# GNN kernel: deeper gather ring over the start-up buffers, node features and residual re-read from DRAM, shared arrival semaphores

A Trainium2 kernel in raw Bass, reviewed for correctness before it was run.

## The reference

~~~python
import numpy as np
import jax
import jax.numpy as jnp
def _softmax(x, axis=-1):
    return jax.nn.softmax(x, axis=axis)
def _gelu(x):
    return jax.nn.gelu(x, approximate=True)
def _silu(x):
    return jax.nn.silu(x)
def _sigmoid(x):
    return jax.nn.sigmoid(x)
def _layernorm(x, axis=-1, eps=1e-05):
    m = jnp.mean(x, axis=axis, keepdims=True)
    v = jnp.var(x, axis=axis, keepdims=True)
    return (x - m) / jnp.sqrt(v + eps)
def _scatter_add(tgt, idx, src, axis=0):
    return tgt.at[idx].add(src)
def _segment_sum(src, seg, n):
    return jax.ops.segment_sum(src, seg, n)
kernel_name = 'mk_gnn_preln_d1_gnn_r8_e49cb8'
def setup_inputs(seed: int=0):
    np.random.seed(seed)
    _w = jnp.asarray
    def _rec_inputs():
        import jax
        import jax.numpy as jnp
        _gk = jax.random.key(seed)
        x = -0.0003713 + 1 * jax.random.normal(jax.random.fold_in(_gk, 1), (6250, 256), jnp.float32)
        src = jax.random.randint(jax.random.fold_in(_gk, 2), (100000,), 0, 6250, jnp.int32)
        dst = jax.random.randint(jax.random.fold_in(_gk, 3), (100000,), 0, 6250, jnp.int32)
        _o = jnp.argsort(dst, stable=True)
        src = src[_o]
        dst = dst[_o]
        return (x, src, dst)
    x, src, dst = _rec_inputs()
    def _L0_gnn_setup():
        import jax, jax.numpy as jnp
        import numpy as np
        N = 6250
        E = 100000
        C = 256
        NOUT = 64
        NL = 4
        def _glorot(key, shape):
            fan_in, fan_out = (shape[-2], shape[-1])
            lim = np.sqrt(6.0 / (fan_in + fan_out)).astype(np.float32)
            return jax.random.uniform(key, shape, jnp.float32, -lim, lim)
        key = jax.random.key(seed)
        ks = jax.random.split(key, 16)
        inp = {'x': jax.random.normal(ks[0], (N, C), jnp.float32), 'src': jax.random.randint(ks[1], (E,), 0, N, jnp.int32), 'dst': jax.random.randint(ks[2], (E,), 0, N, jnp.int32), 'W1s': _glorot(ks[3], (NL - 1, C, C)), 'b1s': jax.random.normal(ks[4], (NL - 1, C), jnp.float32) * 0.01, 'W2s': _glorot(ks[5], (NL - 1, C, C)), 'b2s': jax.random.normal(ks[6], (NL - 1, C), jnp.float32) * 0.01, 'W3s': _glorot(ks[7], (NL - 1, C, C)), 'b3s': jax.random.normal(ks[8], (NL - 1, C), jnp.float32) * 0.01, 'cW1': _glorot(ks[9], (C, C)), 'cb1': jax.random.normal(ks[10], (C,), jnp.float32) * 0.01, 'cW2': _glorot(ks[11], (C, NOUT)), 'cb2': jax.random.normal(ks[12], (NOUT,), jnp.float32) * 0.01, 'cW3': _glorot(ks[13], (NOUT, C)), 'cb3': jax.random.normal(ks[14], (C,), jnp.float32) * 0.01}
        return inp
    _L0_gnn_all = _L0_gnn_setup()
    _L0_gnn_in = {k: v for k, v in _L0_gnn_all.items() if k in ('W1s', 'b1s', 'W2s', 'b2s', 'W3s', 'b3s', 'cW1', 'cb1', 'cW2', 'cb2', 'cW3', 'cb3')}
    del _L0_gnn_all
    return {'x': x, 'src': src, 'dst': dst, 'L0_gnn_W1s': _L0_gnn_in['W1s'], 'L0_gnn_b1s': _L0_gnn_in['b1s'], 'L0_gnn_W2s': _L0_gnn_in['W2s'], 'L0_gnn_b2s': _L0_gnn_in['b2s'], 'L0_gnn_W3s': _L0_gnn_in['W3s'], 'L0_gnn_b3s': _L0_gnn_in['b3s'], 'L0_gnn_cW1': _L0_gnn_in['cW1'], 'L0_gnn_cb1': _L0_gnn_in['cb1'], 'L0_gnn_cW2': _L0_gnn_in['cW2'], 'L0_gnn_cb2': _L0_gnn_in['cb2'], 'L0_gnn_cW3': _L0_gnn_in['cW3'], 'L0_gnn_cb3': _L0_gnn_in['cb3']}
def reference(x, src, dst, L0_gnn_W1s, L0_gnn_b1s, L0_gnn_W2s, L0_gnn_b2s, L0_gnn_W3s, L0_gnn_b3s, L0_gnn_cW1, L0_gnn_cb1, L0_gnn_cW2, L0_gnn_cb2, L0_gnn_cW3, L0_gnn_cb3):
    import jax
    import jax.numpy as jnp
    def _L0_gnn_ref(x, src, dst, W1s, b1s, W2s, b2s, W3s, b3s, cW1, cb1, cW2, cb2, cW3, cb3):
        import jax, jax.numpy as jnp
        import numpy as np
        N = 6250
        E = 100000
        C = 256
        NOUT = 64
        NL = 4
        def _glorot(key, shape):
            fan_in, fan_out = (shape[-2], shape[-1])
            lim = np.sqrt(6.0 / (fan_in + fan_out)).astype(np.float32)
            return jax.random.uniform(key, shape, jnp.float32, -lim, lim)
        def agg(h):
            return jax.ops.segment_sum(h[src], dst, num_segments=N)
        for l in range(NL - 1):
            h = x + agg(x)
            h = jax.nn.relu(h @ W1s[l] + b1s[l])
            h = jax.nn.relu(h @ W2s[l] + b2s[l])
            x = h @ W3s[l] + b3s[l]
        h = x + agg(x)
        h = jax.nn.relu(h @ cW1 + cb1)
        h = jax.nn.relu(h @ cW2 + cb2)
        return h @ cW3 + cb3
    h = jnp.maximum(_layernorm(x, axis=-1), 0.0)
    x = x + _L0_gnn_ref(h, src, dst, L0_gnn_W1s, L0_gnn_b1s, L0_gnn_W2s, L0_gnn_b2s, L0_gnn_W3s, L0_gnn_b3s, L0_gnn_cW1, L0_gnn_cb1, L0_gnn_cW2, L0_gnn_cb2, L0_gnn_cW3, L0_gnn_cb3)
    return x
_drawn_inputs = setup_inputs
def setup_inputs(seed=0):
    import zlib
    import numpy as np
    out = dict(_drawn_inputs(seed))
    spreads = {}
    factors = {'x': 36.531,
     'L0_gnn_b1s': 64.0,
     'L0_gnn_b2s': 39.015,
     'L0_gnn_b3s': 29.823,
     'L0_gnn_cb1': 200.0,
     'L0_gnn_cb2': 200.0,
     'L0_gnn_cb3': 200.0}
    for name, (base, spread) in spreads.items():
        noise = np.random.default_rng([zlib.crc32(name.encode()), seed]).standard_normal(out[name].shape)
        drawn = base * np.exp(spread * noise) if base else spread * noise
        out[name] = jnp.asarray(drawn.astype(out[name].dtype))
    for name, factor in factors.items():
        out[name] = (out[name] * factor).astype(out[name].dtype)
    return out
~~~

## The kernel before

This version passed the check below.

~~~python
from contextlib import ExitStack, contextmanager
import concourse.bass as bass
from concourse import mybir
ALU = mybir.AluOpType
ACT = mybir.ActivationFunctionType
AX = mybir.AxisListType
F32 = mybir.dt.float32
BF16 = mybir.dt.bfloat16
I32 = mybir.dt.int32
U32 = mybir.dt.uint32
P = 128
EPS = 1e-5
def gnn(nc, x, src_cols, src_tail, dst_cols, dst_tail, dst, W1s, b1s, W2s, b2s, W3s, b3s,
        cW1, cb1, cW2, cb2, cW3, cb3, out):
    N, C = x.shape
    E = dst.shape[0]
    NL = W1s.shape[0]
    MID = cW2.shape[1]
    KC = C // P
    ND = -(-N // P)
    NLAST = N - (ND - 1) * P
    NROW = ND * P
    ET = -(-E // P)
    EFULL = E // P
    ETAIL = E - EFULL * P
    BLK = 4
    EB = -(-E // (BLK * P))
    BFULL = E // (BLK * P)
    BTAIL = E - BFULL * BLK * P
    RING = 16
    RINGB = RING // BLK
    HALF = RING // 2
    STEPS = -(-ET // RING)
    SWEEP = STEPS * RING
    SEL = 4
    PARTS = 3
    PW = PARTS * C
    GRP = 7
    NG = ND // GRP
    EC = -(-EB // P)
    BIG = 16384.0
    assert NG * GRP == ND and C == 256 and ETAIL > 0 and BTAIL > 0 and EFULL + 1 == ET and EB * BLK == SWEEP and MID <= P
    tables = [nc.dram_tensor(f"nodes{layer}", (NROW, PW), BF16, kind="Internal").ap() for layer in range(NL + 1)]
    with ExitStack() as ctx:
        def sb(name, shape, dt):
            return ctx.enter_context(nc.sbuf_tensor(name, shape, dt))
        def ps(name, shape):
            return ctx.enter_context(nc.psum_tensor(name, shape, F32))
        def sem(name):
            return ctx.enter_context(nc.semaphore(name))
        xin = sb("xin", [P, ND, C], F32)
        parts = sb("parts", [P, ND, PW], BF16)
        pool_words = sb("pool_words", [P, RING * PW // 2], F32)
        ring = pool_words[:, :].bitcast(BF16).rearrange("p (r c) -> p r c", r=RING)
        select = sb("select", [P, SEL, BLK, P], BF16)
        src_i = sb("src_i", [P, SWEEP], I32)
        dst_i = sb("dst_i", [P, SWEEP], I32)
        dst_f = sb("dst_f", [P, SWEEP], F32)
        staged = sb("staged", [P, RING], I32)
        dst_rows = sb("dst_rows", [P, EC, BLK * P], I32)
        tile_min = sb("tile_min", [P, EC], F32)
        tile_max = sb("tile_max", [P, EC], F32)
        tile_no = sb("tile_no", [P, EC], F32)
        tile_key = sb("tile_key", [P, 2, EC], F32)
        node_lo = sb("node_lo", [P, ND], F32)
        node_hi = sb("node_hi", [P, ND], F32)
        neg_base = sb("neg_base", [P, ND], F32)
        cand = sb("cand", [P, 2, ND, EC], F32)
        bound = sb("bound", [P, 2, ND], F32)
        bcol = sb("bcol", [ND, 2], F32)
        row = sb("row", [1, 8, ND + 1], F32)
        flag = sb("flag", [1, 8], F32)
        walk_f = sb("walk_f", [1, ND + 1, 8], F32)
        walk = sb("walk", [1, (ND + 1) * 8], I32)
        lane = sb("lane", [P, P], F32)
        part_no = sb("part_no", [P, 1], F32)
        ident = sb("ident", [P, P], F32)
        ident_bf = sb("ident_bf", [P, P], BF16)
        eps = sb("eps", [P, 1], F32)
        stats = sb("stats", [P, GRP, 6], F32)
        moments = sb("moments", [P, NG, GRP, 2], F32)
        std = sb("std", [P, NG, GRP], F32)
        rstd = sb("rstd", [P, NG, GRP], F32)
        z = pool_words[:, 0:2 * GRP * C].rearrange("p (b t c) -> p b t c", b=2, t=GRP)
        w1 = sb("w1", [P, NL, KC, C], F32)
        w2 = sb("w2", [P, NL, KC, C], F32)
        w3 = sb("w3", [P, NL, KC, C], F32)
        c1 = sb("c1", [P, KC, C], F32)
        c2 = sb("c2", [P, KC, MID], F32)
        c3 = sb("c3", [MID, C], F32)
        bias1 = sb("bias1", [P, (NL + 1) * KC], F32)
        bias2 = sb("bias2", [P, (NL + 1) * KC], F32)
        bias3 = sb("bias3", [P, NL + 1, C], F32)
        agg = sb("agg", [P, 2 * C], F32)
        aggT = sb("aggT", [P, KC, P], F32)
        h1 = sb("h1", [P, KC, P], F32)
        h2 = sb("h2", [P, KC, P], F32)
        y = sb("y", [P, C], F32)
        rest = sb("rest", [P, C], F32)
        BANK = 512
        ps_agg = ps("ps_agg", [P, 2, BANK])
        ps_t = ps("ps_t", [P, BANK])[:, 0:KC * P].rearrange("p (k n) -> p k n", k=KC)
        ps_1 = ps("ps_1", [P, BANK])[:, 0:KC * P].rearrange("p (k n) -> p k n", k=KC)
        ps_2 = ps("ps_2", [P, BANK])[:, 0:KC * P].rearrange("p (k n) -> p k n", k=KC)
        ps_3 = ps("ps_3", [P, BANK])[:, 0:C]
        ps_w = ps("ps_w", [P, BANK])[:, 0:2 * P].rearrange("p (k n) -> p k n", k=2)
        ps_r = ps("ps_r", [P, BANK])[0:1, 0:2 * P].rearrange("p (k n) -> p k n", k=2)
        cleared = sem("cleared")
        edges_in = sem("edges_in")
        x_in = [sem(f"x_in{g}") for g in range(NG)]
        const_in = sem("const_in")
        made = sem("made")
        dve_step = sem("dve_step")
        bounds_turned = sem("bounds_turned")
        walk_ready = sem("walk_ready")
        const_ready = sem("const_ready")
        var_ready = sem("var_ready")
        std_ready = sem("std_ready")
        z_ready = sem("z_ready")
        z_hi = sem("z_hi")
        z_rest = sem("z_rest")
        z_mid = sem("z_mid")
        z_done = sem("z_done")
        written = sem("written")
        stage_ready = sem("stage_ready")
        arrived = [sem(f"arrived{k}") for k in range(RING)]
        rows_here = sem("rows_here")
        rows_free = sem("rows_free")
        sel_ready = sem("sel_ready")
        sel_free = sem("sel_free")
        passed = sem("passed")
        agg_ready = sem("agg_ready")
        agg_out = sem("agg_out")
        turned = sem("turned")
        turned_out = sem("turned_out")
        mm1 = sem("mm1")
        h1_ready = sem("h1_ready")
        mm2 = sem("mm2")
        h2_ready = sem("h2_ready")
        mm3 = sem("mm3")
        y_ready = sem("y_ready")
        hi_ready = sem("hi_ready")
        rest_ready = sem("rest_ready")
        mid_ready = sem("mid_ready")
        lo_ready = sem("lo_ready")
        stored = sem("stored")
        N_EDGE_DMA = 7
        N_CONST_DMA = 4 + 2 + 3 + 3 * NL
        def totals(eng):
            sweeps = eng.value_load(walk[0:1, 8 * ND:8 * ND + 1], min_val=1, max_val=ND)
            pairs = eng.value_load(walk[0:1, 8 * ND + 1:8 * ND + 2], min_val=EB, max_val=ND * EB)
            return sweeps, pairs
        def blocks_of(eng, node_tile):
            at = node_tile * 8
            def load(k, least, most):
                return eng.value_load(walk[0:1, bass.ds(at + k, 1)], min_val=least, max_val=most)
            return load(0, 0, EB - 1), load(1, 1, EB), load(2, 0, (ND - 1) * EB), load(3, 0, ND * EB)
        def pipeline(eng, body):
            body(0, True, False, False)
            body(1, True, True, False)
            with eng.Fori(2, ND) as d:
                body(d, True, True, True)
            body(ND, False, True, True)
            body(ND + 1, False, False, True)
        block = ctx.enter_context(nc.Block())
        @block.sync
        def _(sp):
            sp.wait_ge(cleared, 4)
            sp.dma_start(dst_rows[:, 0:EC - 1, :], dst[0:(EC - 1) * P * BLK * P].rearrange(
                "(c p e) -> p c e", p=P, e=BLK * P)).then_inc(edges_in, 16)
            left = BFULL - (EC - 1) * P
            sp.dma_start(dst_rows[0:left, EC - 1, :], dst[(EC - 1) * P * BLK * P:BFULL * BLK * P].rearrange(
                "(p e) -> p e", e=BLK * P)).then_inc(edges_in, 16)
            sp.dma_start(dst_rows[left:left + 1, EC - 1, 0:BTAIL],
                         dst[BFULL * BLK * P:E].rearrange("(a e) -> a e", a=1)).then_inc(edges_in, 16)
            sp.dma_start(src_i[:, 0:EFULL], src_cols).then_inc(edges_in, 16)
            sp.dma_start(src_i[0:ETAIL, EFULL:ET], src_tail).then_inc(edges_in, 16)
            sp.dma_start(dst_i[:, 0:EFULL], dst_cols).then_inc(edges_in, 16)
            sp.dma_start(dst_i[0:ETAIL, EFULL:ET], dst_tail).then_inc(edges_in, 16)
            with nc.allow_non_contiguous_dma(reason="biases by channel, once"):
                for b, (hidden, last) in ((bias1, (b1s, cb1)), (bias2, (b2s, None))):
                    sp.dma_start(b[:, 0:NL * KC], hidden.rearrange("l (k p) -> p (l k)", p=P)).then_inc(const_in, 16)
                    if last is not None:
                        sp.dma_start(b[:, NL * KC:], last.rearrange("(k p) -> p k", p=P)).then_inc(const_in, 16)
                sp.dma_start(bias2[0:MID, NL * KC:NL * KC + 1], cb2.rearrange("(p a) -> p a", a=1)).then_inc(const_in, 16)
            sp.dma_start(bias3[:, 0:NL, :], b3s.partition_broadcast(P)).then_inc(const_in, 16)
            sp.dma_start(bias3[:, NL, :], cb3.partition_broadcast(P)).then_inc(const_in, 16)
            sp.dma_start(c1[:, :, :], cW1.rearrange("(k p) m -> p k m", p=P)).then_inc(const_in, 16)
            sp.dma_start(c2[:, :, :], cW2.rearrange("(k p) m -> p k m", p=P)).then_inc(const_in, 16)
            sp.dma_start(c3[:, :], cW3).then_inc(const_in, 16)
            for w, source in ((w1, W1s), (w2, W2s), (w3, W3s)):
                for layer in range(NL):
                    sp.dma_start(w[:, layer, :, :], source[layer].rearrange("(k p) m -> p k m", p=P)
                                 ).then_inc(const_in, 16)
            sp.wait_ge(walk_ready, 1)
            sweeps, _ = totals(sp)
            def layer_rows(layer, last):
                with sp.Fori(0, sweeps * STEPS) as step:
                    rounds = (step + layer * (sweeps * STEPS) + 1) * 16
                    for k in range(RING):
                        sp.wait_ge(arrived[k], rounds)
                        if k % BLK == BLK - 1:
                            sp.sem_inc(rows_here, 1)
            for layer in range(NL + 1):
                layer_rows(layer, layer == NL)
            sp.wait_ge(written, 16 * (NG + NL * ND))
            sp.wait_ge(stored, 16 * ND)
        @block.gpsimd
        def _(pool):
            pool.iota(lane[:, :], pattern=[[1, P]], base=0, channel_multiplier=0,
                      allow_small_or_imprecise_dtypes=True).then_inc(made, 1)
            pool.iota(part_no[:, :], pattern=[[1, 1]], base=0, channel_multiplier=1,
                      allow_small_or_imprecise_dtypes=True).then_inc(made, 1)
            pool.iota(tile_no[:, :], pattern=[[P, EC]], base=0, channel_multiplier=1,
                      allow_small_or_imprecise_dtypes=True).then_inc(made, 1)
            pool.iota(node_lo[:, :], pattern=[[P, ND]], base=0, channel_multiplier=0,
                      allow_small_or_imprecise_dtypes=True).then_inc(made, 1)
            pool.iota(node_hi[:, :], pattern=[[P, ND]], base=P - 1, channel_multiplier=0,
                      allow_small_or_imprecise_dtypes=True).then_inc(made, 1)
            pool.iota(row[0:1, 7, :], pattern=[[1, ND + 1]], base=0, channel_multiplier=0,
                      allow_small_or_imprecise_dtypes=True).then_inc(made, 1)
            pool.wait_ge(walk_ready, 1)
            sweeps, _ = totals(pool)
            pool.wait_ge(edges_in, 16 * N_EDGE_DMA)
            def layer_gathers(layer, last):
                pool.wait_ge(written, (NG + layer * ND) * 16)
                pool.sem_inc(passed, 1)
                with pool.Fori(0, sweeps) as sweep:
                    with pool.Fori(0, STEPS) as step:
                        rounds = pool.snap(step + (sweep + layer * sweeps) * STEPS)
                        for k in range(RING):
                            if k % HALF == 0:
                                half = k // HALF
                                pool.wait_ge(rows_free, rounds * RINGB + (k + HALF) // BLK)
                                pool.sem_inc(passed, 1)
                                pool.tensor_copy(staged[:, k:k + HALF], src_i[:, bass.ds(step * RING + k, HALF)]
                                                 ).then_inc(stage_ready, 1)
                                pool.wait_ge(stage_ready, rounds * 2 + (half + 1))
                                pool.sem_inc(passed, 1)
                            pool.indirect_dma_start(
                                ring[:, k, :], None, tables[layer],
                                bass.IndirectOffsetOnAxis(ap=staged[:, k:k + 1].bitcast(U32), axis=0),
                            ).then_inc(arrived[k], 16)
            for layer in range(NL + 1):
                layer_gathers(layer, layer == NL)
        @block.vector
        def _(dve):
            dve.memset(dst_rows[:, :, :], int(BIG)).then_inc(cleared, 1)
            dve.memset(src_i[:, EFULL:], 0).then_inc(cleared, 1)
            dve.memset(dst_i[:, EFULL:], -1).then_inc(cleared, 1)
            dve.memset(xin[96:P, ND - 1, :], 0.0).then_inc(cleared, 1)
            dve.memset(eps[:, :], EPS).then_inc(const_ready, 1)
            steps = [0]
            def step(instruction):
                steps[0] += 1
                instruction.then_inc(dve_step, 1)
                dve.wait_ge(dve_step, steps[0])
            dve.wait_ge(made, 6)
            dve.tensor_scalar(ident[:, :], lane[:, :], part_no[:, 0:1], None, ALU.is_equal).then_inc(const_ready, 1)
            dve.tensor_scalar(ident_bf[:, :], lane[:, :], part_no[:, 0:1], None, ALU.is_equal).then_inc(const_ready, 1)
            dve.tensor_scalar(neg_base[:, :], node_lo[:, :], -1.0, None, ALU.mult).then_inc(const_ready, 1)
            def normalise(g):
                dve.wait_ge(std_ready, g + 1)
                step(dve.reciprocal(rstd[:, g, :], std[:, g, :]))
                if g >= 2:
                    dve.wait_ge(z_done, g - 1)
                for t in range(GRP):
                    last = dve.tensor_scalar(z[:, g % 2, t, :], xin[:, g * GRP + t, :], moments[:, g, t, 0:1],
                                             rstd[:, g, t:t + 1], ALU.subtract, ALU.mult)
                last.then_inc(z_ready, 1)
            def group(g):
                return parts[:, g * GRP:(g + 1) * GRP, :]
            def split(g):
                dve.wait_ge(z_hi, g + 1)
                dve.wait_ge(z_ready, g + 1)
                dve.scalar_tensor_tensor(out=z[:, g % 2, :, :], in0=z[:, g % 2, :, :], scalar=0.0,
                                         in1=group(g)[:, :, 0:C], op0=ALU.max, op1=ALU.subtract).then_inc(z_rest, 1)
                dve.wait_ge(z_mid, g + 1)
                dve.wait_ge(z_rest, g + 1)
                dve.tensor_tensor(group(g)[:, :, 2 * C:], z[:, g % 2, :, :], group(g)[:, :, C:2 * C],
                                  ALU.subtract).then_inc(z_done, 1)
            def moments_step(g):
                dve.wait_ge(x_in[g], 16 if g < NG - 1 else 32)
                for t in range(GRP):
                    last = dve.bn_stats(stats[:, t, :], xin[:, g * GRP + t, :])
                step(last)
                for t in range(GRP):
                    last = dve.bn_aggr(moments[:, g, t, :], stats[:, t, :])
                last.then_inc(var_ready, 1)
            moments_step(0)
            normalise(0)
            for g in range(NG):
                if g + 1 < NG:
                    moments_step(g + 1)
                    normalise(g + 1)
                split(g)
            dve.wait_ge(edges_in, 16 * N_EDGE_DMA)
            dve.tensor_reduce(tile_min[:, :], dst_rows[:, :, :], AX.X, ALU.min)
            step(dve.tensor_reduce(tile_max[:, :], dst_rows[:, :, :], AX.X, ALU.max))
            dve.tensor_scalar(tile_key[:, 0, :], tile_no[:, :], -BIG, None, ALU.add)
            step(dve.tensor_scalar(tile_key[:, 1, :], tile_no[:, :], 1.0, None, ALU.add))
            for c in range(EC):
                dve.tensor_scalar(cand[:, 0, :, c], node_lo[:, :], tile_max[:, c:c + 1], tile_key[:, 0, c:c + 1],
                                  ALU.is_le, ALU.mult)
                last = dve.tensor_scalar(cand[:, 1, :, c], node_hi[:, :], tile_min[:, c:c + 1],
                                         tile_key[:, 1, c:c + 1], ALU.is_ge, ALU.mult)
            step(last)
            dve.tensor_reduce(bound[:, 0, :], cand[:, 0, :, :], AX.X, ALU.min)
            step(dve.tensor_reduce(bound[:, 1, :], cand[:, 1, :, :], AX.X, ALU.max))
            dve.sem_inc(bounds_turned, 1)
            dve.wait_ge(bounds_turned, 2)
            dve.tensor_reduce(bcol[:, 0:1], ps_w[0:ND, 0, :], AX.X, ALU.min)
            dve.tensor_reduce(bcol[:, 1:2], ps_w[0:ND, 1, :], AX.X, ALU.max).then_inc(bounds_turned, 1)
            dve.wait_ge(bounds_turned, 4)
            dve.tensor_scalar(row[:, 0, 0:ND], ps_r[:, 0, 0:ND], BIG, None, ALU.add)
            dve.tensor_copy(row[:, 1, 0:ND], ps_r[:, 1, 0:ND])
            step(dve.memset(row[:, 2, ND - 1:ND], float(EB - 1)))
            step(dve.tensor_copy(row[:, 2, 0:ND - 1], row[:, 0, 1:ND]))
            step(dve.tensor_tensor(row[:, 3, 0:ND], row[:, 1, 0:ND], row[:, 2, 0:ND], ALU.subtract))
            step(dve.tensor_reduce(flag[:, 0:1], row[:, 3, 0:ND], AX.X, ALU.max))
            step(dve.tensor_scalar(flag[:, 1:2], flag[:, 0:1], 1.5, None, ALU.is_ge))
            dve.tensor_scalar(flag[:, 2:3], flag[:, 1:2], -1.0, 1.0, ALU.mult, ALU.add)
            dve.tensor_scalar(flag[:, 3:4], flag[:, 1:2], float(EB), None, ALU.mult)
            step(dve.tensor_scalar(flag[:, 4:5], flag[:, 1:2], float(EB - 1), 1.0, ALU.mult, ALU.add))
            step(dve.memset(walk_f[:, :, :], 0.0))
            dve.tensor_scalar(walk_f[:, 0:ND, 0], row[:, 0, 0:ND], flag[:, 2:3], None, ALU.mult)
            step(dve.tensor_scalar(row[:, 4, 0:ND], row[:, 2, 0:ND], float(-(EB - 1)), None, ALU.add))
            dve.tensor_scalar(walk_f[:, 0:ND, 1], row[:, 4, 0:ND], flag[:, 2:3], float(EB), ALU.mult, ALU.add)
            dve.tensor_scalar(walk_f[:, 0:ND, 2], row[:, 7, 0:ND], flag[:, 3:4], None, ALU.mult)
            dve.tensor_scalar(walk_f[:, 0:ND, 3], row[:, 7, 0:ND], flag[:, 4:5], None, ALU.mult)
            dve.tensor_scalar(walk_f[:, 0:ND, 4], row[:, 7, 0:ND], float(ND - 1), flag[:, 1:2], ALU.is_ge, ALU.max)
            dve.tensor_scalar(walk_f[:, ND, 0:1], flag[:, 1:2], float(ND - 1), 1.0, ALU.mult, ALU.add)
            step(dve.tensor_scalar(walk_f[:, ND, 1:2], flag[:, 1:2], float(ND * EB - (EB + ND - 1)),
                                   float(EB + ND - 1), ALU.mult, ALU.add))
            dve.tensor_copy(walk[:, :], walk_f[:, :, :].rearrange("a b c -> a (b c)")).then_inc(walk_ready, 1)
            step(dve.tensor_copy(dst_f[:, :], dst_i[:, :]))
            dve.wait_ge(const_ready, 4)
            dve.wait_ge(walk_ready, 1)
            sweeps, pairs = totals(dve)
            dve.wait_ge(const_in, 16 * N_CONST_DMA)
            def layer_sums(layer, last):
                before = dve.snap(layer * pairs)
                gathered = dve.snap(layer * sweeps * EB)
                def body(d, front, middle, back):
                    if front:
                        first, end, row0, pair0 = blocks_of(dve, d)
                        shift = dve.snap(pair0 + before)
                        row_shift = dve.snap(row0 + gathered)
                    def choose(b):
                        pair = dve.snap(b + shift)
                        dve.wait_ge(rows_here, b + row_shift + 1)
                        dve.wait_ge(sel_free, pair + 1)
                        dve.scalar_tensor_tensor(
                            out=select[:, bass.ds(pair & (SEL - 1), 1), :, :].rearrange("p a t j -> p (a t) j"),
                            in0=dst_f[:, bass.ds(b * BLK, BLK)].unsqueeze(2).to_broadcast([P, BLK, P]),
                            scalar=neg_base[:, bass.ds(d, 1)],
                            in1=lane[:, :].unsqueeze(1).to_broadcast([P, BLK, P]),
                            op0=ALU.add, op1=ALU.is_equal).then_inc(sel_ready, 1)
                    if front:
                        choose(first)
                    if middle:
                        dve.wait_ge(turned, layer * ND + d)
                        dve.tensor_copy(aggT[:, :, :], ps_t[:, :, :]).then_inc(turned_out, 1)
                    if back:
                        done = layer * ND + d - 1
                        here = xin if last else parts
                        tile = here[:, bass.ds(d - 2, 1), :].rearrange("p a c -> p (a c)")
                        dve.wait_ge(mm3, done)
                        dve.tensor_tensor(y[:, :], ps_3[:, :], bias3[:, layer, :], ALU.add).then_inc(y_ready, 1)
                        if last:
                            dve.wait_ge(y_ready, done)
                            dve.tensor_tensor(tile, tile, y[:, :], ALU.add).then_inc(lo_ready, 1)
                        else:
                            dve.wait_ge(hi_ready, done)
                            dve.wait_ge(y_ready, done)
                            dve.tensor_tensor(rest[:, :], y[:, :], tile[:, 0:C], ALU.subtract).then_inc(rest_ready, 1)
                    if front:
                        with dve.If(end > first + 1):
                            with dve.Fori(first + 1, end) as b:
                                choose(b)
                    if back and not last:
                        dve.wait_ge(mid_ready, done)
                        dve.wait_ge(rest_ready, done)
                        dve.tensor_tensor(tile[:, 2 * C:3 * C], rest[:, :], tile[:, C:2 * C],
                                          ALU.subtract).then_inc(lo_ready, 1)
                pipeline(dve, body)
            for layer in range(NL + 1):
                layer_sums(layer, layer == NL)
        @block.scalar
        def _(act):
            act.wait_ge(cleared, 4)
            for g in range(NG):
                tiles = GRP if g < NG - 1 else GRP - 1
                act.dma_start(xin[:, g * GRP:g * GRP + tiles, :],
                              x[g * GRP * P:(g * GRP + tiles) * P, :].rearrange("(t p) c -> p t c", p=P)
                              ).then_inc(x_in[g], 16)
            act.dma_start(xin[0:NLAST, ND - 1, :], x[(ND - 1) * P:N, :]).then_inc(x_in[NG - 1], 16)
            act.wait_ge(const_ready, 1)
            def root(g):
                act.wait_ge(var_ready, g + 1)
                act.activation(std[:, g, :], moments[:, g, :, 1], ACT.Sqrt, bias=eps[:, 0:1]).then_inc(std_ready, 1)
            def split(g):
                mine = parts[:, g * GRP:(g + 1) * GRP, :]
                act.wait_ge(z_ready, g + 1)
                act.activation(mine[:, :, 0:C], z[:, g % 2, :, :], ACT.Relu).then_inc(z_hi, 1)
                act.wait_ge(z_rest, g + 1)
                act.copy(mine[:, :, C:2 * C], z[:, g % 2, :, :]).then_inc(z_mid, 1)
                act.wait_ge(z_done, g + 1)
                act.dma_start(tables[0][g * GRP * P:(g + 1) * GRP * P, :].rearrange("(t p) c -> p t c", p=P),
                              mine).then_inc(written, 16)
            root(0)
            for g in range(NG):
                if g + 1 < NG:
                    root(g + 1)
                split(g)
            act.wait_ge(walk_ready, 1)
            act.wait_ge(const_in, 16 * N_CONST_DMA)
            def layer_mlp(layer, last):
                def hidden(ready, done, held, kept, bias, rows):
                    act.wait_ge(ready, done)
                    for k in range(KC if rows == P else 1):
                        act.activation(kept[0:rows, k, :], held[0:rows, k, :], ACT.Relu,
                                       bias=bias[0:rows, layer * KC + k:layer * KC + k + 1]
                                       ).then_inc(h1_ready if kept is h1 else h2_ready, 1)
                def body(d, front, middle, back):
                    if back:
                        done = layer * ND + d - 1
                        mine = parts[:, bass.ds(d - 2, 1), :].rearrange("p a c -> p (a c)")
                    if back and not last:
                        act.wait_ge(y_ready, done)
                        act.copy(mine[:, 0:C], y[:, :]).then_inc(hi_ready, 1)
                    if middle:
                        hidden(mm1, layer * ND + d, ps_1, h1, bias1, P)
                    if back and not last:
                        act.wait_ge(rest_ready, done)
                        act.copy(mine[:, C:2 * C], rest[:, :]).then_inc(mid_ready, 1)
                        act.wait_ge(lo_ready, done)
                        act.dma_start(tables[layer + 1][bass.ds((d - 2) * P, P), :], mine).then_inc(written, 16)
                    if back and last:
                        nodes = NLAST if isinstance(d, int) and d == ND + 1 else P
                        act.wait_ge(lo_ready, done)
                        act.dma_start(out[bass.ds((d - 2) * P, nodes), :],
                                      xin[0:nodes, bass.ds(d - 2, 1), :].rearrange("p a c -> p (a c)")
                                      ).then_inc(stored, 16)
                    if front:
                        act.wait_ge(agg_ready, layer * ND + d + 1)
                        act.copy(agg[:, :], ps_agg[:, bass.ds(d & 1, 1), :].rearrange("p a c -> p (a c)")
                                 ).then_inc(agg_out, 1)
                        ends = act.value_load(walk[0:1, bass.ds(d * 8 + 4, 1)], min_val=0, max_val=1)
                        with act.If(ends > 0):
                            act.sem_inc(rows_free, 1)
                    if middle:
                        hidden(mm2, layer * ND + d, ps_2, h2, bias2, MID if last else P)
                pipeline(act, body)
            for layer in range(NL + 1):
                layer_mlp(layer, layer == NL)
        @block.tensor
        def _(pe):
            pe.sem_inc(rows_free, RINGB)
            pe.sem_inc(sel_free, SEL)
            pe.wait_ge(const_ready, 4)
            pe.wait_ge(bounds_turned, 1)
            pe.transpose(ps_w[0:ND, 0, :], bound[:, 0, :], ident[:, :])
            pe.transpose(ps_w[0:ND, 1, :], bound[:, 1, :], ident[:, :]).then_inc(bounds_turned, 1)
            pe.wait_ge(bounds_turned, 3)
            pe.matmul(ps_r[:, 0, 0:ND], bcol[:, 0:1], ident[0:ND, 0:ND], start=True, stop=True)
            pe.matmul(ps_r[:, 1, 0:ND], bcol[:, 1:2], ident[0:ND, 0:ND], start=True, stop=True
                      ).then_inc(bounds_turned, 1)
            pe.wait_ge(walk_ready, 1)
            _, pairs = totals(pe)
            pe.wait_ge(const_in, 16 * N_CONST_DMA)
            def layer_products(layer, last):
                pe.wait_ge(written, (NG + layer * ND) * 16)
                pe.sem_inc(passed, 1)
                before = pe.snap(layer * pairs)
                a, b, c = (c1, c2, c3) if last else (w1[:, layer], w2[:, layer], w3[:, layer])
                def body(d, front, middle, back):
                    if front:
                        first, end, _, pair0 = blocks_of(pe, d)
                        shift = pe.snap(pair0 + before)
                        bank = pe.snap(d & 1) if not isinstance(d, int) else d & 1
                        sums = ps_agg[:, bass.ds(bank, 1), :].rearrange("p a c -> p (a c)")
                        mine = parts[:, bass.ds(d, 1), :].rearrange("p a c -> p (a c)")
                    def pair(b, frees):
                        number = pe.snap(b + shift)
                        pe.wait_ge(sel_ready, number + 1)
                        sel_slot = pe.snap(number & (SEL - 1))
                        slot = pe.snap((b & (RINGB - 1)) * BLK)
                        for t in range(BLK):
                            sel = select[:, bass.ds(sel_slot, 1), t, :].rearrange("p a j -> p (a j)")
                            rows = ring[:, bass.ds(slot + t, 1), :].rearrange("p a c -> p (a c)")
                            mm = pe.matmul(sums, sel, rows[:, 0:2 * C], start=False, stop=False)
                            if t == 0 and frees:
                                mm.then_inc(rows_free, 1)
                            mm = pe.matmul(sums[:, 0:C], sel, rows[:, 2 * C:3 * C], start=False, stop=False)
                        mm.then_inc(sel_free, 1)
                    if front:
                        pe.matmul(sums, ident_bf[:, :], mine[:, 0:2 * C], start=True, stop=False)
                        pair(first, False)
                    if middle:
                        pe.wait_ge(agg_out, layer * ND + d)
                        for k in range(KC):
                            for half in range(2):
                                mm = pe.matmul(ps_t[:, k, :], agg[:, half * C + k * P:half * C + (k + 1) * P],
                                               ident[:, :], start=(half == 0), stop=(half == 1))
                        mm.then_inc(turned, 1)
                    if back:
                        if last:
                            pe.wait_ge(h2_ready, NL * ND * KC + d - 1)
                            mm = pe.matmul(ps_3[:, :], h2[0:MID, 0, :], c[:, :], start=True, stop=True)
                        else:
                            pe.wait_ge(h2_ready, (layer * ND + d - 1) * KC)
                            for k in range(KC):
                                mm = pe.matmul(ps_3[:, :], h2[:, k, :], c[:, k, :], start=(k == 0), stop=(k == KC - 1))
                        mm.then_inc(mm3, 1)
                    if middle:
                        pe.wait_ge(turned_out, layer * ND + d)
                        for m in range(KC):
                            for k in range(KC):
                                mm = pe.matmul(ps_1[:, m, :], a[:, k, m * P:(m + 1) * P], aggT[:, k, :],
                                               start=(k == 0), stop=(k == KC - 1))
                        mm.then_inc(mm1, 1)
                    if front:
                        with pe.If(end > first + 1):
                            with pe.Fori(first + 1, end) as b_:
                                pair(b_, True)
                        pe.matmul(sums[:, 0:C], ident_bf[:, :], mine[:, 2 * C:3 * C], start=False, stop=True
                                  ).then_inc(agg_ready, 1)
                    if middle:
                        pe.wait_ge(h1_ready, (layer * ND + d) * KC)
                        rows = MID if last else P
                        for m in range(1 if last else KC):
                            for k in range(KC):
                                mm = pe.matmul(ps_2[0:rows, m, :], b[:, k, m * P:m * P + rows], h1[:, k, :],
                                               start=(k == 0), stop=(k == KC - 1))
                        mm.then_inc(mm2, 1)
                pipeline(pe, body)
            for layer in range(NL + 1):
                layer_products(layer, layer == NL)
_INS = ["x", "src", "dst", "W1s", "b1s", "W2s", "b2s", "W3s", "b3s", "cW1", "cb1", "cW2", "cb2", "cW3", "cb3"]
def kernel(**inputs):
    import numpy as np
    import concourse.bacc as bacc
    from concourse.bass_utils import run_bass_kernel_spmd
    nc = bacc.Bacc("TRN2", target_bir_lowering=False, num_devices=1)
    given = {n: np.ascontiguousarray(inputs[n if n in inputs else f"L0_gnn_{n}"]) for n in _INS}
    whole = given["src"].shape[0] // P * P
    def columns(a):
        return np.ascontiguousarray(a[:whole].reshape(-1, P).T), np.ascontiguousarray(a[whole:].reshape(-1, 1))
    arrays = {"x": given["x"]}
    arrays["src_cols"], arrays["src_tail"] = columns(given["src"])
    arrays["dst_cols"], arrays["dst_tail"] = columns(given["dst"])
    for n in _INS[2:]:
        arrays[n] = given[n]
    arrays = {f"in_{n}": a for n, a in arrays.items()}
    args = [nc.dram_tensor(n, a.shape, mybir.dt.from_np(a.dtype), kind="ExternalInput").ap() for n, a in arrays.items()]
    args.append(nc.dram_tensor("out_0", given["x"].shape, F32, kind="ExternalOutput").ap())
    gnn(nc, *args)
    return run_bass_kernel_spmd(nc, [arrays], core_ids=[0]).results[0]["out_0"]
~~~

## The change

The gather ring grows from 4 to 14 blocks of 512 edges, so more indirect gathers are in flight while the tensor engine consumes earlier rows. The SBUF for it comes from no longer keeping all node features and all of `x` on chip. Layer-norm buffers share memory with the ring, each node tile's own rows are re-read from the DRAM table into `own`, and the residual is re-read into `xres`. Indices are staged a round ahead in two buffers, and the four gathers of a block share one arrival semaphore.

~~~diff
--- before.py
+++ after.py
@@ -26,38 +26,42 @@
     BLK = 4
     EB = -(-E // (BLK * P))
     BFULL = E // (BLK * P)
     BTAIL = E - BFULL * BLK * P
-    RING = 16
-    RINGB = RING // BLK
-    HALF = RING // 2
-    STEPS = -(-ET // RING)
-    SWEEP = STEPS * RING
+    RINGB = 14
+    RING = RINGB * BLK
+    SWEEP = EB * BLK
+    ROUNDS = EB // RINGB
     SEL = 4
     PARTS = 3
     PW = PARTS * C
     GRP = 7
     NG = ND // GRP
     EC = -(-EB // P)
     BIG = 16384.0
-    assert NG * GRP == ND and C == 256 and ETAIL > 0 and BTAIL > 0 and EFULL + 1 == ET and EB * BLK == SWEEP and MID <= P
+    assert NG * GRP == ND and C == 256 and ETAIL > 0 and BTAIL > 0 and EFULL + 1 == ET and ROUNDS * RINGB == EB and ROUNDS % 2 == 0 and MID <= P
     tables = [nc.dram_tensor(f"nodes{layer}", (NROW, PW), BF16, kind="Internal").ap() for layer in range(NL + 1)]
     with ExitStack() as ctx:
         def sb(name, shape, dt):
             return ctx.enter_context(nc.sbuf_tensor(name, shape, dt))
         def ps(name, shape):
             return ctx.enter_context(nc.psum_tensor(name, shape, F32))
         def sem(name):
             return ctx.enter_context(nc.semaphore(name))
-        xin = sb("xin", [P, ND, C], F32)
-        parts = sb("parts", [P, ND, PW], BF16)
-        pool_words = sb("pool_words", [P, RING * PW // 2], F32)
-        ring = pool_words[:, :].bitcast(BF16).rearrange("p (r c) -> p r c", r=RING)
+        words = sb("words", [P, RING * PW // 2], F32)
+        ring = words[:, :].bitcast(BF16).rearrange("p (r c) -> p r c", r=RING)
+        XW, ZW = ND * C, 2 * GRP * C
+        xin = words[:, 0:XW].rearrange("p (t c) -> p t c", t=ND)
+        z = words[:, XW:XW + ZW].rearrange("p (b t c) -> p b t c", b=2, t=GRP)
+        zparts = words[:, XW + ZW:].bitcast(BF16).rearrange("p (b t c) -> p b t c", b=2, t=GRP)
+        own = sb("own", [P, PW], BF16)
+        mine = sb("mine", [P, PW], BF16)
+        xres = sb("xres", [P, C], F32)
         select = sb("select", [P, SEL, BLK, P], BF16)
         src_i = sb("src_i", [P, SWEEP], I32)
         dst_i = sb("dst_i", [P, SWEEP], I32)
         dst_f = sb("dst_f", [P, SWEEP], F32)
-        staged = sb("staged", [P, RING], I32)
+        staged = sb("staged", [P, 2, RING], I32)
         dst_rows = sb("dst_rows", [P, EC, BLK * P], I32)
         tile_min = sb("tile_min", [P, EC], F32)
         tile_max = sb("tile_max", [P, EC], F32)
         tile_no = sb("tile_no", [P, EC], F32)
@@ -80,9 +84,8 @@
         stats = sb("stats", [P, GRP, 6], F32)
         moments = sb("moments", [P, NG, GRP, 2], F32)
         std = sb("std", [P, NG, GRP], F32)
         rstd = sb("rstd", [P, NG, GRP], F32)
-        z = pool_words[:, 0:2 * GRP * C].rearrange("p (b t c) -> p b t c", b=2, t=GRP)
         w1 = sb("w1", [P, NL, KC, C], F32)
         w2 = sb("w2", [P, NL, KC, C], F32)
         w3 = sb("w3", [P, NL, KC, C], F32)
         c1 = sb("c1", [P, KC, C], F32)
@@ -120,11 +123,14 @@
         z_hi = sem("z_hi")
         z_rest = sem("z_rest")
         z_mid = sem("z_mid")
         z_done = sem("z_done")
+        group_written = [sem(f"group_written{g}") for g in range(NG)]
         written = sem("written")
+        own_in = sem("own_in")
+        xres_in = sem("xres_in")
         stage_ready = sem("stage_ready")
-        arrived = [sem(f"arrived{k}") for k in range(RING)]
+        arrived = [sem(f"arrived{k}") for k in range(RINGB)]
         rows_here = sem("rows_here")
         rows_free = sem("rows_free")
         sel_ready = sem("sel_ready")
         sel_free = sem("sel_free")
@@ -145,8 +151,14 @@
         lo_ready = sem("lo_ready")
         stored = sem("stored")
         N_EDGE_DMA = 7
         N_CONST_DMA = 4 + 2 + 3 + 3 * NL
+        def nodes_ready(eng, layer):
+            if layer == 0:
+                for g in range(NG):
+                    eng.wait_ge(group_written[g], 16)
+            else:
+                eng.wait_ge(written, layer * ND * 16)
         def totals(eng):
             sweeps = eng.value_load(walk[0:1, 8 * ND:8 * ND + 1], min_val=1, max_val=ND)
             pairs = eng.value_load(walk[0:1, 8 * ND + 1:8 * ND + 2], min_val=EB, max_val=ND * EB)
             return sweeps, pairs
@@ -194,17 +206,16 @@
                                  ).then_inc(const_in, 16)
             sp.wait_ge(walk_ready, 1)
             sweeps, _ = totals(sp)
             def layer_rows(layer, last):
-                with sp.Fori(0, sweeps * STEPS) as step:
-                    rounds = (step + layer * (sweeps * STEPS) + 1) * 16
-                    for k in range(RING):
+                with sp.Fori(0, sweeps * ROUNDS) as step:
+                    rounds = sp.snap((step + layer * (sweeps * ROUNDS) + 1) * (16 * BLK))
+                    for k in range(RINGB):
                         sp.wait_ge(arrived[k], rounds)
-                        if k % BLK == BLK - 1:
-                            sp.sem_inc(rows_here, 1)
+                        sp.sem_inc(rows_here, 1)
             for layer in range(NL + 1):
                 layer_rows(layer, layer == NL)
-            sp.wait_ge(written, 16 * (NG + NL * ND))
+            sp.wait_ge(written, 16 * NL * ND)
             sp.wait_ge(stored, 16 * ND)
         @block.gpsimd
         def _(pool):
             pool.iota(lane[:, :], pattern=[[1, P]], base=0, channel_multiplier=0,
@@ -221,27 +232,32 @@
                       allow_small_or_imprecise_dtypes=True).then_inc(made, 1)
             pool.wait_ge(walk_ready, 1)
             sweeps, _ = totals(pool)
             pool.wait_ge(edges_in, 16 * N_EDGE_DMA)
+            def stage(buffer, column):
+                return pool.tensor_copy(staged[:, buffer, :], src_i[:, bass.ds(column, RING)]).then_inc(stage_ready, 1)
+            stage(0, 0)
             def layer_gathers(layer, last):
-                pool.wait_ge(written, (NG + layer * ND) * 16)
+                nodes_ready(pool, layer)
                 pool.sem_inc(passed, 1)
                 with pool.Fori(0, sweeps) as sweep:
-                    with pool.Fori(0, STEPS) as step:
-                        rounds = pool.snap(step + (sweep + layer * sweeps) * STEPS)
-                        for k in range(RING):
-                            if k % HALF == 0:
-                                half = k // HALF
-                                pool.wait_ge(rows_free, rounds * RINGB + (k + HALF) // BLK)
-                                pool.sem_inc(passed, 1)
-                                pool.tensor_copy(staged[:, k:k + HALF], src_i[:, bass.ds(step * RING + k, HALF)]
-                                                 ).then_inc(stage_ready, 1)
-                                pool.wait_ge(stage_ready, rounds * 2 + (half + 1))
-                                pool.sem_inc(passed, 1)
-                            pool.indirect_dma_start(
-                                ring[:, k, :], None, tables[layer],
-                                bass.IndirectOffsetOnAxis(ap=staged[:, k:k + 1].bitcast(U32), axis=0),
-                            ).then_inc(arrived[k], 16)
+                    with pool.Fori(0, ROUNDS // 2) as two:
+                        for half in range(2):
+                            rounds = pool.snap(two * 2 + half + (sweep + layer * sweeps) * ROUNDS)
+                            blocks = pool.snap(rounds * RINGB)
+                            pool.wait_ge(stage_ready, rounds + 1)
+                            pool.sem_inc(passed, 1)
+                            for k in range(RING):
+                                if k % BLK == 0:
+                                    pool.wait_ge(rows_free, blocks + (k // BLK + 1))
+                                    pool.sem_inc(passed, 1)
+                                if k == RING - BLK:
+                                    stage(1 - half, two * (2 * RING) + RING if half == 0 else
+                                          ((two + 1) % (ROUNDS // 2)) * (2 * RING))
+                                pool.indirect_dma_start(
+                                    ring[:, k, :], None, tables[layer],
+                                    bass.IndirectOffsetOnAxis(ap=staged[:, half, k:k + 1].bitcast(U32), axis=0),
+                                ).then_inc(arrived[k // BLK], 16)
             for layer in range(NL + 1):
                 layer_gathers(layer, layer == NL)
         @block.vector
         def _(dve):
@@ -261,16 +277,14 @@
             dve.tensor_scalar(neg_base[:, :], node_lo[:, :], -1.0, None, ALU.mult).then_inc(const_ready, 1)
             def normalise(g):
                 dve.wait_ge(std_ready, g + 1)
                 step(dve.reciprocal(rstd[:, g, :], std[:, g, :]))
-                if g >= 2:
-                    dve.wait_ge(z_done, g - 1)
                 for t in range(GRP):
                     last = dve.tensor_scalar(z[:, g % 2, t, :], xin[:, g * GRP + t, :], moments[:, g, t, 0:1],
                                              rstd[:, g, t:t + 1], ALU.subtract, ALU.mult)
                 last.then_inc(z_ready, 1)
             def group(g):
-                return parts[:, g * GRP:(g + 1) * GRP, :]
+                return zparts[:, g % 2, :, :]
             def split(g):
                 dve.wait_ge(z_hi, g + 1)
                 dve.wait_ge(z_ready, g + 1)
                 dve.scalar_tensor_tensor(out=z[:, g % 2, :, :], in0=z[:, g % 2, :, :], scalar=0.0,
@@ -362,27 +376,28 @@
                         dve.wait_ge(turned, layer * ND + d)
                         dve.tensor_copy(aggT[:, :, :], ps_t[:, :, :]).then_inc(turned_out, 1)
                     if back:
                         done = layer * ND + d - 1
-                        here = xin if last else parts
-                        tile = here[:, bass.ds(d - 2, 1), :].rearrange("p a c -> p (a c)")
                         dve.wait_ge(mm3, done)
                         dve.tensor_tensor(y[:, :], ps_3[:, :], bias3[:, layer, :], ALU.add).then_inc(y_ready, 1)
                         if last:
                             dve.wait_ge(y_ready, done)
-                            dve.tensor_tensor(tile, tile, y[:, :], ALU.add).then_inc(lo_ready, 1)
+                            dve.wait_ge(xres_in, (d - 1) * 16)
+                            if not isinstance(d, int) or d > 2:
+                                dve.wait_ge(stored, (d - 2) * 16)
+                            dve.tensor_tensor(rest[:, :], xres[:, :], y[:, :], ALU.add).then_inc(lo_ready, 1)
                         else:
                             dve.wait_ge(hi_ready, done)
                             dve.wait_ge(y_ready, done)
-                            dve.tensor_tensor(rest[:, :], y[:, :], tile[:, 0:C], ALU.subtract).then_inc(rest_ready, 1)
+                            dve.tensor_tensor(rest[:, :], y[:, :], mine[:, 0:C], ALU.subtract).then_inc(rest_ready, 1)
                     if front:
                         with dve.If(end > first + 1):
                             with dve.Fori(first + 1, end) as b:
                                 choose(b)
                     if back and not last:
                         dve.wait_ge(mid_ready, done)
                         dve.wait_ge(rest_ready, done)
-                        dve.tensor_tensor(tile[:, 2 * C:3 * C], rest[:, :], tile[:, C:2 * C],
+                        dve.tensor_tensor(mine[:, 2 * C:3 * C], rest[:, :], mine[:, C:2 * C],
                                           ALU.subtract).then_inc(lo_ready, 1)
                 pipeline(dve, body)
             for layer in range(NL + 1):
                 layer_sums(layer, layer == NL)
@@ -399,16 +414,18 @@
             def root(g):
                 act.wait_ge(var_ready, g + 1)
                 act.activation(std[:, g, :], moments[:, g, :, 1], ACT.Sqrt, bias=eps[:, 0:1]).then_inc(std_ready, 1)
             def split(g):
-                mine = parts[:, g * GRP:(g + 1) * GRP, :]
+                mine = zparts[:, g % 2, :, :]
                 act.wait_ge(z_ready, g + 1)
+                if g >= 2:
+                    act.wait_ge(group_written[g - 2], 16)
                 act.activation(mine[:, :, 0:C], z[:, g % 2, :, :], ACT.Relu).then_inc(z_hi, 1)
                 act.wait_ge(z_rest, g + 1)
                 act.copy(mine[:, :, C:2 * C], z[:, g % 2, :, :]).then_inc(z_mid, 1)
                 act.wait_ge(z_done, g + 1)
                 act.dma_start(tables[0][g * GRP * P:(g + 1) * GRP * P, :].rearrange("(t p) c -> p t c", p=P),
-                              mine).then_inc(written, 16)
+                              mine).then_inc(group_written[g], 16)
             root(0)
             for g in range(NG):
                 if g + 1 < NG:
                     root(g + 1)
@@ -422,27 +439,29 @@
                         act.activation(kept[0:rows, k, :], held[0:rows, k, :], ACT.Relu,
                                        bias=bias[0:rows, layer * KC + k:layer * KC + k + 1]
                                        ).then_inc(h1_ready if kept is h1 else h2_ready, 1)
                 def body(d, front, middle, back):
-                    if back:
-                        done = layer * ND + d - 1
-                        mine = parts[:, bass.ds(d - 2, 1), :].rearrange("p a c -> p (a c)")
+                    done = layer * ND + d - 1
+                    nodes = NLAST if isinstance(d, int) and d == ND + 1 else P
+                    if front:
+                        act.dma_start(own[:, :], tables[layer][bass.ds(d * P, P), :]).then_inc(own_in, 16)
+                    if back and last:
+                        act.dma_start(xres[0:nodes, :], x[bass.ds((d - 2) * P, nodes), :]).then_inc(xres_in, 16)
                     if back and not last:
                         act.wait_ge(y_ready, done)
+                        if layer or not isinstance(d, int) or d > 2:
+                            act.wait_ge(written, (done - 1) * 16)
                         act.copy(mine[:, 0:C], y[:, :]).then_inc(hi_ready, 1)
                     if middle:
                         hidden(mm1, layer * ND + d, ps_1, h1, bias1, P)
                     if back and not last:
                         act.wait_ge(rest_ready, done)
                         act.copy(mine[:, C:2 * C], rest[:, :]).then_inc(mid_ready, 1)
                         act.wait_ge(lo_ready, done)
-                        act.dma_start(tables[layer + 1][bass.ds((d - 2) * P, P), :], mine).then_inc(written, 16)
+                        act.dma_start(tables[layer + 1][bass.ds((d - 2) * P, P), :], mine[:, :]).then_inc(written, 16)
                     if back and last:
-                        nodes = NLAST if isinstance(d, int) and d == ND + 1 else P
                         act.wait_ge(lo_ready, done)
-                        act.dma_start(out[bass.ds((d - 2) * P, nodes), :],
-                                      xin[0:nodes, bass.ds(d - 2, 1), :].rearrange("p a c -> p (a c)")
-                                      ).then_inc(stored, 16)
+                        act.dma_start(out[bass.ds((d - 2) * P, nodes), :], rest[0:nodes, :]).then_inc(stored, 16)
                     if front:
                         act.wait_ge(agg_ready, layer * ND + d + 1)
                         act.copy(agg[:, :], ps_agg[:, bass.ds(d & 1, 1), :].rearrange("p a c -> p (a c)")
                                  ).then_inc(agg_out, 1)
@@ -450,8 +469,9 @@
                         with act.If(ends > 0):
                             act.sem_inc(rows_free, 1)
                     if middle:
                         hidden(mm2, layer * ND + d, ps_2, h2, bias2, MID if last else P)
+                nodes_ready(act, layer)
                 pipeline(act, body)
             for layer in range(NL + 1):
                 layer_mlp(layer, layer == NL)
         @block.tensor
@@ -469,35 +489,31 @@
             pe.wait_ge(walk_ready, 1)
             _, pairs = totals(pe)
             pe.wait_ge(const_in, 16 * N_CONST_DMA)
             def layer_products(layer, last):
-                pe.wait_ge(written, (NG + layer * ND) * 16)
-                pe.sem_inc(passed, 1)
                 before = pe.snap(layer * pairs)
                 a, b, c = (c1, c2, c3) if last else (w1[:, layer], w2[:, layer], w3[:, layer])
                 def body(d, front, middle, back):
                     if front:
                         first, end, _, pair0 = blocks_of(pe, d)
                         shift = pe.snap(pair0 + before)
                         bank = pe.snap(d & 1) if not isinstance(d, int) else d & 1
                         sums = ps_agg[:, bass.ds(bank, 1), :].rearrange("p a c -> p (a c)")
-                        mine = parts[:, bass.ds(d, 1), :].rearrange("p a c -> p (a c)")
-                    def pair(b, frees):
+                    def pair(b, opens):
                         number = pe.snap(b + shift)
                         pe.wait_ge(sel_ready, number + 1)
                         sel_slot = pe.snap(number & (SEL - 1))
-                        slot = pe.snap((b & (RINGB - 1)) * BLK)
+                        slot = pe.snap((b % RINGB) * BLK)
                         for t in range(BLK):
                             sel = select[:, bass.ds(sel_slot, 1), t, :].rearrange("p a j -> p (a j)")
                             rows = ring[:, bass.ds(slot + t, 1), :].rearrange("p a c -> p (a c)")
-                            mm = pe.matmul(sums, sel, rows[:, 0:2 * C], start=False, stop=False)
-                            if t == 0 and frees:
+                            mm = pe.matmul(sums, sel, rows[:, 0:2 * C], start=opens and t == 0, stop=False)
+                            if t == 0 and not opens:
                                 mm.then_inc(rows_free, 1)
                             mm = pe.matmul(sums[:, 0:C], sel, rows[:, 2 * C:3 * C], start=False, stop=False)
                         mm.then_inc(sel_free, 1)
                     if front:
-                        pe.matmul(sums, ident_bf[:, :], mine[:, 0:2 * C], start=True, stop=False)
-                        pair(first, False)
+                        pair(first, True)
                     if middle:
                         pe.wait_ge(agg_out, layer * ND + d)
                         for k in range(KC):
                             for half in range(2):
@@ -522,10 +538,12 @@
                         mm.then_inc(mm1, 1)
                     if front:
                         with pe.If(end > first + 1):
                             with pe.Fori(first + 1, end) as b_:
-                                pair(b_, True)
-                        pe.matmul(sums[:, 0:C], ident_bf[:, :], mine[:, 2 * C:3 * C], start=False, stop=True
+                                pair(b_, False)
+                        pe.wait_ge(own_in, (layer * ND + d + 1) * 16)
+                        pe.matmul(sums[:, 0:C], ident_bf[:, :], own[:, 2 * C:3 * C], start=False, stop=False)
+                        pe.matmul(sums, ident_bf[:, :], own[:, 0:2 * C], start=False, stop=True
                                   ).then_inc(agg_ready, 1)
                     if middle:
                         pe.wait_ge(h1_ready, (layer * ND + d) * KC)
                         rows = MID if last else P
~~~

## The check

The check is the build for the chip, then a run in the instruction-level simulator with its race detector on. The run must end, and the outputs must be finite and agree with the reference within bounds. The ways it can end:

A. it passes
B. a data race: two accesses to the same memory (SBUF, PSUM or DRAM) that nothing orders, a PSUM bank conflict among them
C. a semaphore race: a wait that different increments can meet, or an increment or clear that is not ordered with a wait and can change what the wait sees
D. deadlock or hang: instructions wait on each other for ever, whether the build finds the cycle, the simulator stops, or the run times out
E. NaN or inf turns up in an output or on the way
F. wrong values: finite, but they differ from the reference by more than the check allows
G. a read of memory that was never written or still holds another tile's data, or an access out of bounds
H. the build refuses the kernel: no space, an operand or instruction that the hardware rules do not allow, or a check of the builder such as low-precision accumulation
I. the chip stops the program with an error

## The review, before the run

With these inputs ND=49, EB=196, RINGB=14, RING=56, ROUNDS=14 and SWEEP=784. The assertion holds, since 14·14=196 and 14 is even. `words` has 21504 floats. `xin` takes 12544 and `z` 3584, and the remaining 5376 are exactly 2·7·768 bf16. SBUF use falls by about 60 KB per partition.

**Ring over xin, z and zparts.** The first gather follows `nodes_ready(pool, 0)`, which waits for all seven `group_written[g]`. Each such DMA follows `z_done`, which follows every DVE read of `xin` and `z` and, through `z_mid`, ACT's reads. This is ordered.

**Dropped `z_done` wait in `normalise`.** The only reader of `z[g%2]` it covered is DVE's own `tensor_tensor` in `split(g-2)`. `step(last)` in `moments_step(g)` waits on a later DVE instruction, so that read is finished. ACT's reads were awaited through `z_hi` and `z_mid`.

**zparts reuse.** ACT waits `group_written[g - 2]` before the Relu. DVE's write of the low part follows `z_hi`.

**Shared `arrived`.** The Trainium skill's DMA page warns that transfers sharing a semaphore can fill each other's counts. Here the wait is for 64·(round+1), the full total of four. The next round's gathers into that block wait on `rows_free`, which descends from this wait, so no later increment can help meet it.

**`rows_free`.** Block j of round r waits for 14r+j+1, hence 14(r−1)+j+1 frees. But for the one free per layer that ACT gives, the last of these comes from the first matmul of block 14(r−1)+j+1, which was already issued, so there is no deadlock. Per layer PE frees 195 blocks and ACT one, 196 in total.

**`staged`.** `stage(1 - half, …)` runs at k=52 after `rows_free` reaches 14r+14, so every block of round r−1 is freed and its gathers have landed. Round r waits for `rounds + 1` stages, one initial plus one per round. The largest column is 6·112+56=728, ending at 784. The wrap `(two + 1) % 7` gives column 0 for the next layer.

**Slots.** `b % RINGB` agrees with `k // BLK`, because rounds start at multiples of 14.

**`own`.** It is a single buffer, reloaded at the start of ACT's body(d). ACT's body(d−1) waited for `agg_ready`, which is attached to PE's last read of `own`. PE waits `(layer * ND + d + 1) * 16`. `nodes_ready(act, layer)` orders the DRAM read after the table writes.

**`mine`.** ACT waits `written ≥ (done - 1) * 16` before the first overwrite, and DVE's write follows `mid_ready`.

**`rest` and `xres` in the last layer.** DVE waits `stored ≥ (d-2)*16` and `xres_in ≥ (d-1)*16`. ACT waited for `lo_ready` of the previous tile before reloading `xres`. The last tile loads 106 rows. The other partitions hold older finite data and are not stored.

**PSUM.** The first selection matmul has `start=opens and t == 0`, so it clears the bits of its whole bank, as the Trainium skill's PSUM page describes, and it covers all 512 columns. Later matmuls accumulate, and the full-width own-row matmul closes the group. PE saw `agg_out` for tile d−2 in body(d−1); across layers, body(ND) waits for tile 48.

**Dropped PE wait on `written`.** PE no longer reads `parts`. Its ring reads follow `sel_ready`, `rows_here` and `arrived`.

**Sums and final waits.** The node's own rows still contribute all three parts, and `sp` waits for 16·147 and 16·49. Only the accumulation order changes.

**Least trust.** The place is the new builder usage: `%` by 14 and by 7 on register values, and `words[:, XW + ZW:].bitcast(BF16)` at a nonzero offset. If the builder lacks a modulo or bounds it loosely, the build stops. If the bitcast does not scale its offset, the buffers overlap. Next comes the up to 56 gathers in flight, where there were 16.

Chances: A 80%, B 5%, C 3%, D 2%, E 1%, F 2%, G 1%, H 5%, I 1%.

Forecast: A

## The result

The version passed the check.

## Why

The pass fits an order in which every reuse hangs on a wait. No run with a part left out is shown, so the reasons below come from reading the code.

**Start-up buffers under the ring.** `xin`, `z` and `zparts` occupy 12544 + 3584 + 5376 = 21504 words, exactly `words`. The first gather may overwrite them only after `nodes_ready(pool, 0)` has seen all seven `group_written[g]`. Each of those DMAs follows `z_done`, and so the last VectorE read of that group's `xin` and `z`.

**`zparts` reuse.** `act.wait_ge(group_written[g - 2], 16)` precedes the Relu into the same half. A semaphore per group matters here. With one shared semaphore and a wait for `(g - 1) * 16`, partial increments from the DMA of group g−1 could stand in for those still missing from group g−2.

**Shared `arrived`.** Four gathers add 64 to one semaphore, and `sp` waits for the round total, `* (16 * BLK)`. The next four gathers into that block wait on `rows_free`, which descends from that very wait. An intermediate threshold, such as 16 for the first gather alone, would not have said which gather had landed.

**`rows_free`.** PE starts it at 14. The edges are sorted, so one tile's last block is the next tile's first. The non-opening trips then number 195 per layer, and ACT adds one at the end: 196 = 14 · 14. Block j of round r waits for 14r + j + 1, which leaves the number of frees in step with the slots.

**Slots.** `(b % RINGB) * BLK` replaces a mask. The old `b & (RINGB - 1)` with 14 would send block 2 to slot 0, because 2 & 13 = 0, and PE would read the wrong rows.

**`staged`.** `if k == RING - BLK` stands after the wait for 14r + 14, so every gather of round r−1 has landed and has read its indices. At `k == 0` only block 0 of that round would be known to be free, and the copy could overwrite indices still needed.

**`own`.** It has one buffer. ACT reloads it in body(d) after waiting in body(d−1) for `agg_ready`. That increment sits on the last matmul that reads `own`. PE waits `(layer * ND + d + 1) * 16`. On the earlier of the two `own` matmuls, the increment would let ACT read the PSUM bank and reload `own` while PE still used both.

**PSUM.** With the opening identity matmul gone, `start=opens and t == 0` moves the clearing to a matmul of all 512 columns. Had it landed on the `0:C` matmul, it would have cleared the bits of the whole bank, and the first partial sums in `0:C` would have been overwritten.

**`mine`, `rest`, `xres`.** `written`, `stored`, `xres_in` and `lo_ready` allow one transfer of each in flight. For the first `rest` of the last layer the `stored` wait asks for 0 and holds nothing back. No more is needed, because VectorE waited for `mid_ready` in the layer before, which covers ScalarE's read of `rest`, and its `y_ready` wait just before covers VectorE's own.

**Not settled.** For sorted edges `flag[:, 1:2]` comes out 0, so the fallback with a full sweep per node tile was not run. The pass shows that the builder takes `%` on register values and the offset bitcast, but not how it lowers them. It says nothing of speed.

## On a chip

The Trainium skill's page on debugging hangs names too many descriptors for the SBUF carveout on the Pool queue as a cause of hangs. The code now allows up to 56 indirect gathers in flight where the ring held 16. Nothing shown says whether the simulator models that limit, so a chip run would have to settle it.

## The review in hindsight

The forecast was right. What decided it was following each reuse back to a named wait and putting totals on it: 64 per round for `arrived`, 196 frees per layer for `rows_free`, and 14r+14 before `stage(1 - half, …)`. The single-buffer `own` was closed in the same way through `agg_ready`.

Two gaps are real, though neither hid a fault that this check showed. The review says "Per layer PE frees 195 blocks and ACT one" without saying that this holds for one sweep, which rests on sorted edges. In the fallback each tile would give 195 and one, and that path was left unmentioned.

For `rest` it gave only the `stored` wait, which at `d` equal to 2 asks for 0 and holds nothing back. The first write of the last layer rests instead on VectorE's earlier `mid_ready` wait, for ScalarE's read, and on its `y_ready` wait, for its own read, and the review did not say so.

The places it trusted least, `%` and the offset bitcast, were questions about the builder that reading could not close. The build accepted both.

## What to carry to other kernels

When resident data is replaced by small buffers that are refilled, find for each buffer the wait that proves the last reader has finished before the refill starts. When several DMAs share a semaphore, wait only for the full total of all that are issued up to the end of a batch, and see that the next batch cannot start before its issuer knows that total to be reached, by a wait of its own or, as here, behind another engine's wait for it; otherwise give each transfer its own semaphore. When a ring size stops being a power of two, replace every mask used as a modulo of that size. When the first matmul of a PSUM group changes, check that the new one carries the start flag.
